# A change to a kernel

A Trainium2 kernel in raw Bass for eight cores. Each change is traced through the code before it is run; then its result is given, and at the end why.

## The inputs

From the reference program:

~~~python
kernel_name = 'mk_sandwich_d1_jaxref_1024_01be95'
def setup_inputs(seed: int = 0):
    np.random.seed(seed)
    _w = jnp.asarray
    def _L0_attn_setup():
        import jax, jax.numpy as jnp
        import numpy as np
        key = jax.random.key(seed)
        k1, k2, k3 = jax.random.split(key, 3)
        N, S, D = (8, 2048, 1024)
        x = jax.random.normal(k1, (N, S, D), dtype=jnp.float32)
        std = np.sqrt(2.0 / D).astype(np.float32)
        w_lhs = jax.random.normal(k2, (1, 1, D), dtype=jnp.float32) * std
        w_rhs = jax.random.normal(k3, (1, 1, D), dtype=jnp.float32) * std
        return {'x': x, 'w_lhs': w_lhs, 'w_rhs': w_rhs}
    _L0_attn_in = _L0_attn_setup()
    def _L0_ffn_setup():
        import jax, jax.numpy as jnp
        import numpy as np
        N_EXPERTS = 8
        TOP_K = 2
        D_MODEL = 1024
        HIDDEN = 4096
        ROUTED_H = 1024
        BATCH, SEQ = (2, 4096)
        key = jax.random.key(seed)
        ks = jax.random.split(key, 8)
        std = 0.02
        return {'x': jax.random.normal(ks[0], (BATCH, SEQ, D_MODEL), dtype=jnp.float32), 'w12': std * jax.random.normal(ks[1], (N_EXPERTS, 2 * ROUTED_H, D_MODEL), dtype=jnp.float32), 'w3': std * jax.random.normal(ks[2], (N_EXPERTS, D_MODEL, ROUTED_H), dtype=jnp.float32), 'shared_w1': std * jax.random.normal(ks[3], (HIDDEN, D_MODEL), dtype=jnp.float32), 'shared_w2': std * jax.random.normal(ks[4], (HIDDEN, D_MODEL), dtype=jnp.float32), 'shared_w3': std * jax.random.normal(ks[5], (D_MODEL, HIDDEN), dtype=jnp.float32), 'router_w': std * jax.random.normal(ks[6], (N_EXPERTS, D_MODEL), dtype=jnp.float32), 'expert_bias': jnp.zeros((N_EXPERTS,), dtype=jnp.float32)}
    _L0_ffn_in = _L0_ffn_setup()
    _d = {
        "L0_attn_x": _L0_attn_in["x"],
        "L0_attn_w_lhs": _L0_attn_in["w_lhs"],
        "L0_attn_w_rhs": _L0_attn_in["w_rhs"],
        "L0_ffn_w12": _L0_ffn_in["w12"],
        "L0_ffn_w3": _L0_ffn_in["w3"],
        "L0_ffn_shared_w1": _L0_ffn_in["shared_w1"],
        "L0_ffn_shared_w2": _L0_ffn_in["shared_w2"],
        "L0_ffn_shared_w3": _L0_ffn_in["shared_w3"],
        "L0_ffn_router_w": _L0_ffn_in["router_w"],
        "L0_ffn_expert_bias": _L0_ffn_in["expert_bias"],
    }
    _x0 = _d["L0_attn_x"]
    _d["L0_attn_x"] = jax.random.normal(jax.random.fold_in(jax.random.key(seed), 1), (8, 2048, 1024), dtype=_x0.dtype)
    del _x0
    return _d
~~~

## The kernel

This version passes the check below. Parts that the changes do not touch are left out, as marked.

~~~python
import numpy as np
import concourse.bass as bass
import concourse.mybir as mybir
from concourse.bass_utils import run_bass_kernel_spmd
F32 = mybir.dt.float32
BF16 = mybir.dt.bfloat16
I32 = mybir.dt.int32
U32 = mybir.dt.uint32
AX = mybir.AxisListType.X
ALU = mybir.AluOpType
ACT = mybir.ActivationFunctionType
P = 128
D = 1024
NCD = D // P
H_SH = 4096
NEXP = 8
RH = 1024
EPS = 1e-5
KB = 1024
NT = 16
T = NT * P
S_PIECES = [3, 3, 3, 3, 3, 3, 3, 3, 3, 3, 2]
UNITS = [[(0, 0), (1, 1)]] + [[(u + 1, (u + 1) % 2)] for u in range(1, 8)] + [[(9, 1), (10, 0)]]
NSU = len(UNITS)
assert sum(S_PIECES) * P == H_SH
DG = D + 2 * NEXP
NB = 16
XS_BLOCKS = NEXP * NB + 2
YS_BLOCKS = 40
NR = 4
NCST = 2 * NR * NEXP + NB + NEXP
def _act_table_idx(nc, set_name):
    from concourse.hw_specs import get_activation_tables
    for idx, name in enumerate(get_activation_tables(nc.m.arch).keys()):
        if name == set_name:
            return idx
    raise KeyError(set_name)
def build_program():
    QB = 512
    NQB = T // QB
    QT_PER_B = QB // P
    nc = bass.Bass("TRN2", target_bir_lowering=False, dynamic_dma_scratch_size=8 * KB)
    x_d = nc.dram_tensor("x", [T, D], F32, kind="ExternalInput").ap()
    wl_d = nc.dram_tensor("wl", [P, NCD], F32, kind="ExternalInput").ap()
    wr_d = nc.dram_tensor("wr", [P, NCD], F32, kind="ExternalInput").ap()
    ws_d = [nc.dram_tensor(f"ws{u}", [P, n * 3 * KB], F32, kind="ExternalInput").ap()
            for u, n in enumerate(S_PIECES)]
    we_d = nc.dram_tensor("we", [2 * NEXP, P, 12 * KB], F32, kind="ExternalInput").ap()
    rwt_d = nc.dram_tensor("rwt", [P, NCD * NEXP], F32, kind="ExternalInput").ap()
    cst_d = nc.dram_tensor("cst", [P, 3 * P + NCST], F32, kind="ExternalInput").ap()
    x2s_d = nc.dram_tensor("x2s", [T, D], F32, kind="Internal").ap()
    xs_d = nc.dram_tensor("xs", [XS_BLOCKS * P, DG // 2], I32, kind="Internal").ap()
    ys_d = nc.dram_tensor("ys", [YS_BLOCKS * P, D], F32, kind="Internal").ap()
    out_d = nc.dram_tensor("out", [T, D], F32, kind="ExternalOutput").ap()
    ARENA_B = 215 * KB
    _arena = nc.alloc_sbuf_tensor("arena0", [P, ARENA_B], mybir.dt.uint8)
    SB_BASE = nc.lookup_mloc(_arena).addr
    def sb_at(name, shape, dtype, off):
        fb = int(np.prod(shape[1:])) * mybir.dt.size(dtype)
        assert 0 <= off and off + fb <= ARENA_B, (name, off)
        return nc.alloc_sbuf_tensor_at(name, shape, dtype, offset=SB_BASE + off)
    a_fm = sb_at("afm", [P, NCD, T], BF16, 0)
    n1_fm = sb_at("n1fm", [P, NCD, T], BF16, 32 * KB)
    n1_tm = [sb_at(f"n1tm{i}", [P, D], BF16, (68 + 2 * i) * KB) for i in range(NT)]
    P_T = [sb_at(f"pt{b}", [P, NT, QB], BF16, (100 + 16 * b) * KB) for b in range(NQB)]
    x_off = [164, 168, 172, 192, 148, 152, 156, 160]
    x_r = [sb_at(f"xr{b}", [P, D], F32, o * KB) for b, o in enumerate(x_off)]
    sq = [sb_at(f"sq{b}", [P, NCD, P], BF16, (176 + 2 * b) * KB) for b in range(2)]
    lnb = [sb_at(f"lnb{b}", [1, 512], F32, o * KB) for b, o in enumerate((180, 182))]
    negb_row = sb_at("negb", [1, T], BF16, 184 * KB)
    zrow = sb_at("zrow", [P, DG // 2], I32, 188 * KB)
    n2_t = sb_at("n2fm", [P, NCD, T], BF16, 0)
    n2_fm = [n2_t[:, c, :] for c in range(NCD)]
    x2t = [sb_at(f"x2t{b}", [P, D], F32, (176 + 4 * b) * KB) for b in range(2)]
    n2_off = [184 * KB, 184 * KB + 2 * DG, 206 * KB] + [100 * KB + 2 * DG * b for b in range(7)]
    n2_buf = [0, 1, 2, 3, 4, 5, 6, 7, 8, 9, 0, 1, 3, 4, 5, 6]
    n2tm = [sb_at(f"n2tm{b}", [P, DG], BF16, o) for b, o in enumerate(n2_off)]
    s_off = [32 * KB, 50 * KB]
    e_off = [68 * KB, 92 * KB]
    s_all = [[sb_at(f"sall_{b}_{n}", [P, n * 3, KB], BF16, s_off[b]) for n in (2, 3)] for b in range(2)]
    s_w12 = [[s_all[b][n - 2][:, 0:2 * n, :].rearrange("p (n k) (c q) -> p n k c q", k=2, q=P)
              for n in (2, 3)] for b in range(2)]
    s_w3 = [[s_all[b][n - 2][:, 2 * n:3 * n, :] for n in (2, 3)] for b in range(2)]
    e_all = [sb_at(f"eall_{h}", [P, 12, KB], BF16, e_off[h]) for h in range(2)]
    e_w12 = [e_all[h][:, 0:8, :].rearrange("p (k c2) (c1 q) -> p k (c2 c1) q", k=2, q=512) for h in range(2)]
    e_w3 = [e_all[h][:, 8:12, :] for h in range(2)]
    acc = [sb_at(f"acc{i}", [P, D], F32, (116 + 4 * i) * KB) for i in range(NT)]
    ffn_off = [180 * KB]
    def sb_ffn(name, shape, dtype):
        o = ffn_off[0]
        ffn_off[0] += (int(np.prod(shape[1:])) * mybir.dt.size(dtype) + 63) // 64 * 64
        return sb_at(name, shape, dtype, o)
    xT = sb_ffn("xT", [P, NCD, P], BF16)
    xst = sb_ffn("xst", [P, DG], BF16)
    G = sb_ffn("G", [P, D], BF16)
    GT = sb_ffn("GT", [P, NCD, P], BF16)
    sg = [sb_ffn(f"sg{b}", [P, 512], F32) for b in range(2)]
    ysb = sb_ffn("ysb", [P, D], F32)
    SG_off = ffn_off[0]
    SG = [[sb_ffn(f"SG{b}_{j}", [P, 512], BF16) for j in range(6)] for b in range(2)]
    SG_end = ffn_off[0]
    rprod, rhot = (sb_at(n, [P, P], F32, (193 * KB + i * 512)) for i, n in enumerate(("rprod", "rhot")))
    NX2 = 4
    x2r = [sb_at(f"x2r{b}", [P, D], F32, (92 + 4 * b) * KB) for b in range(NX2)]
    osb = [sb_at(f"osb{b}", [P, D], F32, (108 + 4 * b) * KB) for b in range(2)]
    pp = SG_off
    def sb_seq(name, shape, dtype):
        nonlocal pp
        t = sb_at(name, shape, dtype, pp)
        fb = int(np.prod(shape[1:])) * mybir.dt.size(dtype)
        pp += (fb + 63) // 64 * 64
        return t
    wlv = sb_seq("wlv", [P, NCD], F32)
    wrv = sb_seq("wrv", [P, NCD], F32)
    wprod = sb_seq("wprod", [P, NCD], F32)
    tinyv = sb_seq("tinyv", [P, 1], F32)
    zf = sb_seq("zf", [P, P], F32)
    mv1 = sb_seq("mv1", [P, 2 * NT], F32)
    ve1, r1, nm1 = (sb_seq(n, [P, NT], F32) for n in ("ve1", "r1", "nm1"))
    assert pp <= 206 * KB and 206 * KB + 2 * DG <= SG_end
    pp = SG_end
    mhalf = sb_seq("mhalf", [P, 1], F32)
    onesb = sb_seq("onesb", [P, P], BF16)
    idnb = sb_seq("idnb", [P, P], BF16)
    ltri = sb_seq("ltri", [P, P], BF16)
    rwt_sb = sb_seq("rwt", [P, NCD, NEXP], BF16)
    RC = NR * NEXP
    csts = sb_seq("csts", [P, NCST], F32)
    biasr, iotaE, thr, base0 = (csts[:, 0:RC], csts[:, RC:2 * RC], csts[:, 2 * RC:2 * RC + NB],
                                csts[:, 2 * RC + NB:NCST])
    sc, vsc, mx8, ixf, E1, E2, tmp, prod = (
        sb_seq(n, [P, RC], F32) for n in ("sc", "vsc", "mx8", "ixf", "E1", "E2", "tmp", "prod"))
    ix8 = sb_seq("ix8", [P, RC], U32)
    M = sb_seq("M", [P, RC], BF16)
    base, cnt8, nb8, inc8, st8, one8, delta = (
        sb_seq(n, [P, NEXP], F32) for n in ("base", "cnt8", "nb8", "inc8", "st8", "one8", "delta"))
    slot = [sb_seq(f"slot{k}", [P, NT], F32) for k in range(2)]
    eF = [sb_seq(f"eF{k}", [P, NT], F32) for k in range(2)]
    idy = [sb_seq(f"idy{k}", [P, NT], U32) for k in range(2)]
    idx = [sb_seq(f"idx{k}", [P, NT], U32) for k in range(2)]
    gate = sb_seq("gate", [P, NEXP], F32)
    gs_i = sb_seq("gs_i", [P, NEXP], I32)
    ge_i = sb_seq("ge_i", [P, NEXP], I32)
    gap_i = sb_seq("gap_i", [P, NEXP], I32)
    shift = sb_seq("shift", [P, NT], F32)
    mvy, mv2 = (sb_seq(n, [P, 2 * NT], F32) for n in ("mvy", "mv2"))
    vey, ry, d2y, ve2, r2, nm2, den = (
        sb_seq(n, [P, NT], F32) for n in ("vey", "ry", "d2y", "ve2", "r2", "nm2", "den"))
    bns = [sb_seq(f"bns{b}", [P, 12], F32) for b in range(2)]
    mv, vpe, rstd, nmr, bnst = mv2, ve2, r2, nm2, bns
    assert pp <= ARENA_B, f"persist overflow {pp}"
    class Ps:
        def __init__(self):
            self.gs = []
        def alloc(self, name, shape, dtype=F32):
            g = nc.psum_tensor(name, shape, dtype)
            h = g.__enter__()
            self.gs.append(g)
            return h
        def close(self):
            for g in reversed(self.gs):
                g.__exit__(None, None, None)
            self.gs = []
# ... lines 164 to 186 left out
    def mksem(name):
        g = nc.semaphore(name)
        h = g.__enter__()
        sem_guards.append(g)
        return h
    names = ("s_c s_w s_cg s_z x20 x21 "
             "pe act dve pool ws0 ws1 we0 we1 "
             "yg0 yg1 yg2 yg3 yk0 yk1 yk2 yk3 xr0 xr1 xr2 xr3 os0 os1 "
             "cr_ha cr_hb cr_h1a cr_h2a cr_h1b cr_h2b cr_sa cr_sb cr_tp cr_gt cr_o cr_of "
             "cr_xp cr_xT cr_xl cr_xf cr_y cr_ys").split()
    names += [f"xl{i}" for i in range(8)]
    names += [f"sct{i}" for i in range(len(n2tm))]
    S = {n: mksem(n) for n in names}
    cnt = {n: 0 for n in names}
    _sem_name = {id(S[n]): n for n in names}
    def inc(s, n=1):
        cnt[_sem_name[id(s)]] += n
        return cnt[_sem_name[id(s)]]
    def cur(s):
        return cnt[_sem_name[id(s)]]
    ops = {"sync": [], "gpsimd": [], "tensor": [], "scalar": [], "vector": []}
    def E(eng, fn, drain=False):
        ops[eng].append((fn, drain))
    def W(eng, s, v):
        E(eng, lambda e, s=s, v=v: e.wait_ge(s, v))
    def dma(eng, out_ap, in_ap, s):
        v = inc(s, 16)
        E(eng, lambda e, o=out_ap, i=in_ap, ss=s: e.dma_start(out=o, in_=i).then_inc(ss, 16))
        return v
    x_tiled = x_d.rearrange("(n p) d -> n p d", p=P)
    x2s_tiled = x2s_d.rearrange("(n p) d -> n p d", p=P)
    xs_z = xs_d.rearrange("(n p) d -> p n d", p=P)
    ys_z = ys_d.rearrange("(n p) (a d) -> p n a d", p=P, d=P)
    out_tiled = out_d.rearrange("(n p) d -> n p d", p=P)
    TBL_LNEXP = _act_table_idx(nc, "natural_log_exp_and_others")
    TBL_SIG = _act_table_idx(nc, "sigmoid_and_others")
    TBL_SILU = _act_table_idx(nc, "silu_and_others")
    def load_table(idx):
        E("scalar", lambda e, idx=idx: e.add_instruction(
            mybir.InstLoadActFuncSet(name=nc.get_next_instruction_name(),
                                     act_func_set_id=idx, ins=[], outs=[])))
    load_table(TBL_LNEXP)
    waited = {}
    def wt(eng, tok):
        if tok is None:
            return
        if tok[0] == "dec":
            E(eng, lambda e: e.wait_ge(S[tok[1]], tok[2]).then_inc(S[tok[1]], -tok[2]))
        elif tok[0] == "peek":
            W(eng, S[tok[1]], tok[2])
        elif waited.get((eng, tok[0]), 0) < tok[1]:
            waited[(eng, tok[0])] = tok[1]
            W(eng, S[tok[0]], tok[1])
    def put(eng, fn, sem, drain=False):
        v = inc(S[sem])
        E(eng, lambda e: fn(e).then_inc(S[sem], 1), drain)
        return (sem, v)
    def give(eng, fn, sem):
        E(eng, lambda e: fn(e).then_inc(S[sem], 1))
    def credit(eng, sem, n=1):
        E(eng, lambda e: e.sem_inc(S[sem], n))
    def mm(out, lhsT, rhs, start, stop):
        return lambda e: e.matmul(out, lhsT, rhs, start=start, stop=stop, skip_group_check=True)
    def load(eng, out, in_, sem):
        return (sem, dma(eng, out, in_, S[sem]))
    def load_s_piece(p):
        n, sl = S_PIECES[p], slot_of[p]
        dma("gpsimd", s_all[sl][n - 2][:, 0:2 * n, :],
            ws_d[p][:, 0:n * 2 * KB].rearrange("p (a b) -> p a b", b=KB), S[f"ws{sl}"])
        dma("gpsimd", s_all[sl][n - 2][:, 2 * n:3 * n, :],
            ws_d[p][:, n * 2 * KB:n * 3 * KB].rearrange("p (a b) -> p a b", b=KB), S[f"ws{sl}"])
        s_loaded[p] = (f"ws{sl}", cur(S[f"ws{sl}"]))
    def load_e_half(k, h):
        for q in range(3):
            dma("gpsimd", e_all[h][:, 4 * q:4 * q + 4, :],
                we_d[2 * k + h, :, 4 * q * KB:(4 * q + 4) * KB].rearrange("p (a b) -> p a b", b=KB),
                S[f"we{h}"])
        e_loaded[(k, h)] = (f"we{h}", cur(S[f"we{h}"]))
    s_loaded, e_loaded = {}, {}
    slot_of = {p: sl for unit in UNITS for p, sl in unit}
    tiles_of = [[(p, sl, j) for p, sl in unit for j in range(S_PIECES[p])] for unit in UNITS]
    def V(fn, drain=True):
        E("vector", fn, drain)
    NXB = len(x_r)
    x_free, x_tok = {}, {}
    def x_load(n, buf):
        wt("sync", x_free.get(buf))
        x_tok[n] = load("sync", x_r[buf][:], x_tiled[n % NT], f"xl{buf}")
    load_table(TBL_LNEXP)
# ... lines 276 to 282 left out
        c_tok = load("sync", t_[:], o_, "s_c")
    for t_, o_ in ((idnb[:], cst_d[:, P:2 * P]), (onesb[:], cst_d[:, 0:P]), (ltri[:], cst_d[:, 2 * P:3 * P]),
                   (rwt_sb[:].rearrange("p c e -> p (c e)"), rwt_d[:, :])):
        cg_tok = load("gpsimd", t_, o_, "s_cg")
    E("vector", lambda e: e.memset(mhalf[:], -0.5))
    E("vector", lambda e: e.memset(tinyv[:], 1e-30))
    E("vector", lambda e: e.memset(zrow[:], 0))
    z_tok = put("vector", lambda e: e.memset(zf[:], 0.0), "dve")
    wt("gpsimd", z_tok)
    wt("scalar", z_tok)
    wt("tensor", cg_tok)
    def moments(src, i, mv_):
        b = i % 2
        V(lambda e: e.bn_stats(bns[b][:, 0:6], src[:, 0:512]), False)
        V(lambda e: e.bn_stats(bns[b][:, 6:12], src[:, 512:1024]))
        V(lambda e: e.bn_aggr(mv_[:, 2 * i:2 * i + 2], bns[b][:]))
    def rsqrt(i, r_, ve_, tok):
        wt("gpsimd", tok)
        return put("gpsimd", lambda e: e.tensor_tensor(r_[:, i:i + 1], ve_[:, i:i + 1], mhalf[:], ALU.pow), "pool")
    r1_tok, n1_tok, tp_tok, n1f_tok, af_tok, sq_tok, brow_tok = {}, {}, {}, {}, {}, {}, {}
    negb_tok, brow_free, lnb_free = {}, {}, {}
# ... lines 304 to 307 left out
    def tile(i):
        return slice(i * P, (i + 1) * P)
    def ln1_stats(i):
        wt("vector", x_tok[i])
        moments(x_r[i % NXB], i, mv1)
        t = put("vector", lambda e: e.tensor_scalar(
            ve1[:, i:i + 1], mv1[:, 2 * i + 1:2 * i + 2], float(EPS), None, ALU.add), "dve")
        r1_tok[i] = rsqrt(i, r1, ve1, t)
    def ln1_apply(i):
        wt("vector", r1_tok[i])
        t = put("vector", lambda e: e.tensor_scalar(
            nm1[:, i:i + 1], mv1[:, 2 * i:2 * i + 1], r1[:, i:i + 1], -1.0, ALU.mult, ALU.mult), "dve")
        wt("scalar", x_tok[i])
        wt("scalar", t)
# ... lines 322 to 325 left out
    def ln1_T(i):
        wt("tensor", n1_tok[i])
        wt("tensor", n1f_tok.get(i - 2))
        for c in range(NCD):
            f = lambda e, c=c: e.transpose(tp[i % 2][:, c, :], n1_tm[i][:, c * P:(c + 1) * P], idnb[:])
            if c == NCD - 1:
                tp_tok[i] = put("tensor", f, "pe")
            else:
                E("tensor", f)
    def ln1_fm(i):
        wt("scalar", tp_tok[i])
        n1f_tok[i] = put("scalar", lambda e: e.activation(n1_fm[:, :, tile(i)], tp[i % 2][:], ACT.Copy), "act")
# ... lines 338 to 370 left out
    def scores(b, it):
        k = ng[0] % 4
        ng[0] += 1
        q = slice(b * QB, (b + 1) * QB)
        wt("tensor", n1f_tok[QT_PER_B * b + QT_PER_B - 1])
        wt("tensor", af_tok[it])
        wt("tensor", stp_free.get(k))
        for c in range(NCD):
            E("tensor", mm(stp[k][:], a_fm[:, c, tile(it)], n1_fm[:, c, q], c == 0, False))
        wt("tensor", negb_tok[b])
        mm_s[0] = put("tensor", mm(stp[k][:], onesb[0:1, :], negb_row[:, q], False, True), "pe")
        to_exp.append((b, it, k, mm_s[0]))
    to_exp = []
    def exps():
        while to_exp:
            exp1(*to_exp.pop(0))
    def exp1(b, it, k, tok):
        wt("scalar", tok)
        exp_tok[b] = stp_free[k] = put("scalar", lambda e: e.activation(P_T[b][:, it, :], stp[k][:], ACT.Exp), "act")
    ready = []
    for s in range(NT + 3):
# ... lines 392 to 407 left out
        for _ in range(2):
            if ready:
                scores(*ready.pop(0))
        if s == NT - 1:
            wt("sync", z_tok)
            for z in range(XS_BLOCKS // 13):
                dma("sync", xs_z[:, z * 13:(z + 1) * 13, :],
                    zrow[:].rearrange("p (o d) -> p o d", o=1).to_broadcast([P, 13, DG // 2]), S["s_z"])
            for z in range(32, YS_BLOCKS):
                dma("sync", ys_z[:, z], zf[:].rearrange("p (a d) -> p a d", a=1).to_broadcast([P, NCD, P]), S["s_z"])
    exps()
    for g in ready:
        scores(*g)
        exps()
    z_done = ("s_z", cur(S["s_z"]))
    av_tok, den_tok, y_free, ry_tok, r2_tok, x2_tok, n2a_tok, tp2_tok, n2_tok, logit_tok = (
        {}, {}, {}, {}, {}, {}, {}, {}, {}, {})
    def av(g):
        b, s = g // QT_PER_B, g % QT_PER_B
        o = g % 2
        wt("tensor", exp_tok[b if g == 0 else NQB - 1])
        wt("tensor", y_free.get(g - 2))
        wt("tensor", brow_free[NQB - 1])
        for it in range(NT):
# ... lines 432 to 436 left out
            if it == NT - 1:
                av_tok[g] = put("tensor", f, "pe")
            else:
                E("tensor", f)
    def y1(g):
        o = g % 2
        s = slice(g, g + 1)
        wt("vector", av_tok[g])
        V(lambda e: e.tensor_copy(den[:, s], denp[o][:]), False)
        moments(avp[o], g, mvy)
        V(lambda e: e.scalar_tensor_tensor(d2y[:, s], den[:, s], float(EPS), den[:, s], ALU.mult, ALU.mult))
        t = put("vector", lambda e: e.tensor_add(vey[:, s], d2y[:, s], mvy[:, 2 * g + 1:2 * g + 2]), "dve")
        ry_tok[g] = rsqrt(g, ry, vey, t)
# ... lines 450 to 502 left out
    RPOS = 128
    def e3(t, n=NEXP):
        return t[:].rearrange("p (i e) -> p i e", e=n)
    def over(t, n):
        return t[:].rearrange("p (o e) -> p o e", o=1).to_broadcast([P, n, NEXP])
# ... lines 508 to 557 left out
    def scatter(i):
        b = n2_buf[i]
        wt("gpsimd", idx_tok[i // NR])
        wt("gpsimd", n2a_tok[i])
        wt("gpsimd", z_done)
        for k in range(2):
            v = inc(S[f"sct{b}"], 16)
            E("gpsimd", lambda e, k=k: e.indirect_dma_start(
                out=xs_d[:, :], out_offset=bass.IndirectOffsetOnAxis(ap=idx[k][:, i:i + 1], axis=0),
                in_=n2tm[b][:].bitcast(I32), in_offset=None).then_inc(S[f"sct{b}"], 16))
        sct[i] = buf_free[b] = (f"sct{b}", v)
    for g in range(4):
# ... lines 570 to 597 left out
    def n2_turn(g):
        if g == NT - 2:
            n2a(NT - 1)
        n2t(g)
        if g == NT - 1:
            for i in range(NT - NR, NT):
                logits(i)
    wt("gpsimd", av_tok[NT - 1])
    load_e_half(0, 0)
    BT, BX = 2, 3
    pair_free = [y_free[NT - 2], y_free[NT - 1]]
    bank_free = [None] * 4
# ... lines 610 to 614 left out
    state = {}
    e_done = {}
    rel = []
    hooks = []
    post = {"u": None}
    def p1(u, tb, j, mid=None):
        pr = grp[0] % 2
        grp[0] += 1
# ... lines 623 to 631 left out
        for k in range(2):
            for c in range(NCD):
                f = mm(hp[pr][k][:], w[:, jl, k, c, :], n2_fm[c][:, q], c == 0, c == NCD - 1)
                if c == NCD - 1:
                    toks.append(put("tensor", f, "pe"))
                else:
                    E("tensor", f)
            if k == 0:
# ... lines 640 to 642 left out
                wt("scalar", toks[0])
                ta = put("scalar", lambda e: e.activation(sg[pr][:], hp[pr][0][:], ACT.Silu), "act")
                for r in rel_act:
                    r(ta)
# ... lines 647 to 651 left out
        wt("vector", SG_free[b])
        tv = put("vector", lambda e: e.tensor_mul(SG[b][j][:], sg[pr][:], hp[pr][1][:]), "dve")
        pair_free[pr] = tv
        last_p1[0] = toks[1]
        if hooks:
            hooks.pop(0)()
        return tv
    rel_act = []
    last_add = [None]
    last_p1 = [None]
    def p2(u, tb, b, ready):
        tiles = tiles_of[u]
        wt("tensor", ready)
        for tt in range(4):
            ti = tb * 4 + tt
            for h in range(2):
                k = banks[bank_i[0] % len(banks)]
                bank_i[0] += 1
                wt("tensor", bank_free[k])
                for j, (piece, sl, jl) in enumerate(tiles):
                    w = s_w3[sl][S_PIECES[piece] - 2]
                    f = mm(ob[k][:], SG[b][j][:, tt * P:(tt + 1) * P], w[:, jl, h * 512:(h + 1) * 512],
                           j == 0, j == len(tiles) - 1)
                    if j == len(tiles) - 1:
                        t = put("tensor", f, "pe")
                    else:
                        E("tensor", f)
                wt("vector", t)
                a = acc[ti][:, h * 512:(h + 1) * 512]
                if u == 0 and ti == NT - 1:
                    wt("vector", x2_tok[NT - 2])
                if u == NSU - 1:
                    wt("vector", yk_tok[ti])
                if u == 0:
                    bank_free[k] = put("vector", lambda e, a=a, k=k: e.tensor_copy(a, ob[k][:]), "dve")
                else:
                    bank_free[k] = put("vector", lambda e, a=a, k=k: e.tensor_add(a, a, ob[k][:]), "dve")
                last_add[0] = bank_free[k]
            if u == NSU - 1:
                final_stats(ti)
        SG_free[b] = t
        return t
    regs = {}
    for eng, et in (("tensor", nc.tensor), ("scalar", nc.scalar), ("vector", nc.vector), ("sync", nc.sync)):
        regs[eng] = [nc.alloc_register(et.engine, f"{n}_{eng}") for n in ("blo", "bhi")]
    def load_regs(eng, lo_ap, hi_ap):
        wt(eng, state["tab"])
        lo, hi = regs[eng]
        E(eng, lambda e: e.reg_load(lo, lo_ap))
        E(eng, lambda e: e.reg_load(hi, hi_ap))
    def loop(eng, body):
# ... lines 703 to 708 left out
        def f(e):
            with e.If_lt(lo, hi):
                with e.Fori(lo, hi) as i:
                    i.min_val, i.max_val = 0, 38
                    reg["i"] = i
                    for fn, dr in inner:
                        fn(e)
                        if dr:
                            e.drain()
        E(eng, f)
    def e_h(half, which):
        for c in range(NCD):
            f = mm(hp[half][which][:], xT[:, c, :], e_w12[half][:, which, c, :], c == 0, c == NCD - 1)
            if c == NCD - 1:
                give("tensor", f, f"cr_h{which + 1}{'ab'[half]}")
            else:
                E("tensor", f)
    def e_T():
        wt("tensor", ("dec", "cr_hb", 1))
        for j in range(NCD):
            f = lambda e, j=j: e.transpose(tps[:, j, :], G[:, j * P:(j + 1) * P], idnb[:])
            if j == NCD - 1:
                give("tensor", f, "cr_tp")
            else:
                E("tensor", f)
    def e_X():
        wt("tensor", ("dec", "cr_xl", 16))
        for c in range(NCD):
            f = lambda e, c=c: e.transpose(xps[:, c, :], xst[:, c * P:(c + 1) * P], idnb[:])
            if c == NCD - 1:
                give("tensor", f, "cr_xp")
            else:
                E("tensor", f)
# ... lines 742 to 752 left out
    def act_h(half):
        wt("scalar", ("dec", f"cr_h1{'ab'[half]}", 1))
        give("scalar", lambda e: e.activation(sg[half][:], hp[half][0][:], ACT.Silu), f"cr_s{'ab'[half]}")
    def act_out():
        wt("scalar", ("dec", "cr_o", 1))
        wt("scalar", ("dec", "cr_ys", 16))
        give("scalar", lambda e: e.activation(ysb[:, 0:512], ob[0][:], ACT.Copy), "cr_y")
        wt("scalar", ("dec", "cr_o", 1))
        give("scalar", lambda e: e.activation(ysb[:, 512:1024], ob[1][:], ACT.Copy), "cr_y")
    def dve_h(half, k):
        ab = "ab"[half]
        wt("vector", ("dec", f"cr_s{ab}", 1))
        wt("vector", ("dec", f"cr_h2{ab}", 1))
        give("vector", lambda e: e.scalar_tensor_tensor(
            G[:, half * 512:(half + 1) * 512], sg[half][:], gate[:, k:k + 1], hp[half][1][:], ALU.mult, ALU.mult),
             f"cr_h{ab}")
    def dve_T():
        wt("vector", ("dec", "cr_tp", 1))
        give("vector", lambda e: e.tensor_copy(GT[:], tps[:]), "cr_gt")
    def dve_X():
        wt("vector", ("dec", "cr_xp", 1))
        V(lambda e: e.drain(), False)
        V(lambda e: e.tensor_copy(gate[:], xst[:, D:DG].bitcast(F32)))
        credit("vector", "cr_xf")
        give("vector", lambda e: e.tensor_copy(xT[:], xps[:]), "cr_xT")
    def expert(k, pending):
        for eng in ("tensor", "scalar", "vector"):
            load_regs(eng, gs_i[0:1, k:k + 1], ge_i[0:1, k:k + 1])
            E(eng, lambda e, eng=eng: e.reg_add(regs[eng][0], regs[eng][0], 1))
        wt("tensor", e_loaded[(k, 0)])
        wt("tensor", ("dec", "cr_xT", 1))
        wt("tensor", pair_free[0])
        e_h(0, 0)
        e_h(0, 1)
        act_h(0)
        dve_h(0, k)
        if pending is not None:
            pending()
        wt("tensor", e_loaded[(k, 1)])
        wt("tensor", pair_free[1])
        e_h(1, 0)
        e_h(1, 1)
        act_h(1)
        dve_h(1, k)
        wt("tensor", bank_free[BX])
        e_X()
        dve_X()
        for b in (BT, 0, 1):
            wt("tensor", bank_free[b])
        credit("tensor", "cr_of")
        def pe_turn(i):
            wt("tensor", ("dec", "cr_xT", 1))
            wt("tensor", ("dec", "cr_ha", 1))
            e_h(0, 0)
            e_T()
            e_h(0, 1)
            e_h(1, 0)
            e_h(1, 1)
            e_X()
            e_S2()
        def act_turn(i):
            act_h(0)
            act_h(1)
            act_out()
        def dve_turn(i):
            dve_T()
            dve_h(0, k)
            dve_h(1, k)
            dve_X()
        loop("tensor", pe_turn)
        loop("scalar", act_turn)
        loop("vector", dve_turn)
        pair_free[0], pair_free[1] = ("dec", "cr_ha", 1), None
        bank_free[0], bank_free[1] = ("dec", "cr_of", 1), None
        bank_free[BT], bank_free[BX] = None, ("peek", "cr_xT", 1)
        grp[0] = 0
        bank_i[0] = 0
    def expert_mid():
        e_T()
        dve_T()
    def expert_end(k):
        e_S2()
        act_out()
        rel.append(lambda t: e_done.__setitem__(k, t))
        rel_act.append(lambda t: e_done.__setitem__((k, "act"), t))
    def r_last():
        load_table(TBL_SIG)
        route_a(NT // NR - 1)
        load_table(TBL_SILU)
        credit("scalar", "cr_ys", 16)
    def r_blocks():
        bank_free[BT] = pos_free[NT // NR - 1]
        bank_free[BX] = n2_tok[NT - 1]
        V(lambda e: e.drain(), False)
        V(lambda e: e.tensor_sub(cnt8[:], base[:], base0))
        V(lambda e: e.tensor_tensor(
            rprod[:].rearrange("p (e k) -> p e k", k=NB),
            cnt8[:].rearrange("p (e o) -> p e o", o=1).to_broadcast([P, NEXP, NB]),
            thr.rearrange("p (o k) -> p o k", o=1).to_broadcast([P, NEXP, NB]), ALU.is_gt))
        V(lambda e: e.reduce_sum(nb8[:], rprod[:].rearrange("p (e k) -> p e k", k=NB), axis=AX))
        V(lambda e: e.tensor_scalar(nb8[:], nb8[:], 1.0, None, ALU.max), False)
        V(lambda e: e.memset(one8[:], 1.0))
        V(lambda e: e.tensor_tensor_scan(inc8[:], one8[:], nb8[:], 0.0, ALU.mult, ALU.add), False)
        V(lambda e: e.tensor_scalar(gap_i[:], nb8[:], -1.0, float(NB), ALU.mult, ALU.add))
        V(lambda e: e.tensor_sub(st8[:], inc8[:], nb8[:]), False)
        V(lambda e: e.tensor_copy(ge_i[:], inc8[:]))
        state["tab"] = put("vector", lambda e: e.tensor_copy(gs_i[:], st8[:]), "dve", drain=True)
    def r_out():
        V(lambda e: e.scalar_tensor_tensor(delta[:], st8[:], float(P), base0, ALU.mult, ALU.subtract))
        for k in range(2):
            V(lambda e, k=k: e.tensor_tensor(
                e3(rhot), iotaE[:, 0:NEXP].rearrange("p (o e) -> p o e", o=1).to_broadcast([P, NT, NEXP]),
                eF[k][:].rearrange("p (i o) -> p i o", o=1).to_broadcast([P, NT, NEXP]), ALU.is_equal))
            V(lambda e: e.tensor_tensor(e3(rprod), e3(rhot), over(delta, NT), ALU.mult))
            V(lambda e: e.reduce_sum(vpe[:], e3(rprod), axis=AX))
            state["idy"] = put("vector", lambda e, k=k: e.tensor_add(idy[k][:], vpe[:], slot[k][:]), "dve", drain=True)
    def blocks_begin():
        for b in buf_free:
            wt("sync", buf_free[b])
        load_regs("sync", gs_i[0:1, 0:1], ge_i[0:1, NEXP - 1:NEXP])
        ends = [nc.alloc_register(nc.sync.engine, f"end{k}") for k in range(NEXP - 1)]
        gaps = [nc.alloc_register(nc.sync.engine, f"gap{k}") for k in range(NEXP - 1)]
        row, past = (nc.alloc_register(nc.sync.engine, n) for n in ("row", "past"))
        for k in range(NEXP - 1):
            E("sync", lambda e, k=k: e.reg_load(ends[k], ge_i[0:1, k:k + 1]))
            E("sync", lambda e, k=k: e.reg_load(gaps[k], gap_i[0:1, k:k + 1]))
        def place(e):
            e.reg_mov(row, ahead)
            for k in range(NEXP - 1):
                e.reg_alu(past, ahead, ends[k], op=ALU.is_ge)
                e.reg_alu(past, past, gaps[k], op=ALU.mult)
                e.reg_add(row, row, past)
        def rows(e):
            r = e.snap(row, min_val=0, max_val=XS_BLOCKS - 1)
            e.dma_start(out=xst[:].bitcast(I32), in_=xs_d[bass.ts(r, P), :]).then_inc(S["cr_xl"], 16)
        ahead = nc.alloc_register(nc.sync.engine, "ahead")
        E("sync", lambda e: e.dma_start(out=xst[:].bitcast(I32), in_=xs_d[0:P, :]).then_inc(S["cr_xl"], 16))
        E("sync", lambda e: e.reg_mov(ahead, 1))
        E("sync", place)
        wt("sync", ("dec", "cr_xf", 1))
        E("sync", rows)
        def sp_turn(i):
            E("sync", lambda e: e.reg_add(ahead, ahead, 1))
            E("sync", place)
            wt("sync", ("dec", "cr_xf", 1))
            E("sync", rows)
            wt("sync", ("dec", "cr_y", 2))
            credit("sync", "cr_of")
            E("sync", lambda e: e.dma_start(out=ys_d[bass.ts(i(), P), :], in_=ysb[:]).then_inc(S["cr_ys"], 16))
        loop("sync", sp_turn)
    def then(*fs):
        def f():
            for g, a in fs:
                g(*a)
        return f
    def e0_load():
        for b in buf_free:
            wt("gpsimd", buf_free[b])
        load_e_half(0, 1)
    hooks += [then((n2_turn, (NT - 2,)), (route_b, (2,)), (scatter, (8,))),
              then((n2_turn, (NT - 1,)), (scatter, (9,))),
              then((r_last, ()), (scatter, (10,))),
              then((ranks, (3,)), (scatter, (11,))),
              then((route_b, (3,)), (r_blocks, ()), (scatter, (12,))),
              then((r_out, ()), (scatter, (13,))),
              then((scatter, (14,)), (scatter, (15,)), (blocks_begin, ()), (e0_load, ()))]
    yk_tok = {}
    def gathers():
        wt("gpsimd", e_done[(NEXP - 1, "act")])
        wt("gpsimd", ("peek", "cr_ys", 16))
        wt("gpsimd", e_done[NEXP - 1])
        wt("gpsimd", last_add[0])
        first = {}
        def gather(i, k):
            s = f"{'yg' if k == 0 else 'yk'}{i % 4}"
            v = inc(S[s], 16)
            E("gpsimd", lambda e: e.indirect_dma_start(
                out=acc[i][:], out_offset=None, in_=ys_d[:, :],
                in_offset=bass.IndirectOffsetOnAxis(ap=idy[k][:, i:i + 1], axis=0),
                compute_op=ALU.add).then_inc(S[s], 16))
            return (s, v)
        for i in range(NT + 2):
            if i < NT:
                first[i] = gather(i, 0)
            if i >= 2:
                wt("gpsimd", first[i - 2])
                wt("gpsimd", yk_tok.get(i - 6))
                yk_tok[i - 2] = gather(i - 2, 1)
    def final_stats(i):
        b = i % 2
        a = acc[i]
        V(lambda e: e.drain(), False)
        V(lambda e: e.bn_stats(bnst[b][:, 0:6], a[:, 0:512]), False)
        V(lambda e: e.bn_stats(bnst[b][:, 6:12], a[:, 512:1024]))
        V(lambda e: e.bn_aggr(mv[:, 2 * i:2 * i + 2], bnst[b][:]))
        t = put("vector", lambda e: e.tensor_scalar(
            vpe[:, i:i + 1], mv[:, 2 * i + 1:2 * i + 2], float(EPS), None, ALU.add), "dve")
        wt("gpsimd", t)
        state[("rstd", i)] = put("gpsimd", lambda e: e.tensor_tensor(
            rstd[:, i:i + 1], vpe[:, i:i + 1], mhalf[:], ALU.pow), "pool")
        if i > 0:
            final_out(i - 1)
        if i == NT - 1:
            final_out(i)
    def x2_load(i):
        if i < NX2:
            wt("sync", e_done[NEXP - 1])
        wt("sync", state.get(("add", i - NX2)))
        state[("x2", i)] = load("sync", x2r[i % NX2][:], x2s_tiled[i, :, :], f"xr{i % NX2}")
    def final_out(i):
        b = i % 2
        wt("vector", state[("rstd", i)])
        V(lambda e: e.tensor_scalar(nmr[:, i:i + 1], mv[:, 2 * i:2 * i + 1], -1.0, None, ALU.mult))
        t = put("vector", lambda e: e.scalar_tensor_tensor(
            nmr[:, i:i + 1], nmr[:, i:i + 1], rstd[:, i:i + 1], shift[:, i:i + 1], ALU.mult, ALU.add), "dve")
        wt("scalar", t)
        wt("scalar", state.get(("out", i - 2)))
        t = put("scalar", lambda e: e.activation(osb[b][:], acc[i][:], ACT.Identity,
                                                 bias=nmr[:, i:i + 1], scale=rstd[:, i:i + 1]), "act")
        wt("gpsimd", t)
        wt("gpsimd", state[("x2", i)])
        state[("add", i)] = put("gpsimd", lambda e: e.tensor_tensor(
            osb[b][:], osb[b][:], x2r[i % NX2][:], ALU.add), "pool")
        wt("sync", state[("add", i)])
        state[("out", i)] = load("sync", out_tiled[i, :, :], osb[b][:], f"os{b}")
        if i + NX2 < NT:
            x2_load(i + NX2)
    pending = None
    for u in range(NSU):
        nt = len(tiles_of[u])
        for tb in range(4):
            b = nblk[0] % 2
            for j in range(nt):
                k = u - 1 if j == 0 and tb == 0 and u >= 1 else None
                before_e0 = u == 0 and tb == 3 and j == nt - 1
                if before_e0:
                    wt("tensor", bank_free[BX])
                    e_X()
                tok = p1(u, tb, j, None if k is None else expert_mid)
                if before_e0:
                    dve_X()
                if k is not None:
                    expert_end(k)
                    if k + 1 < NEXP:
                        state["next_e"] = k + 1
                elif state.get("next_e") is not None:
                    k = state.pop("next_e")
                    wt("gpsimd", e_done[k - 1])
                    load_e_half(k, 0)
                    load_e_half(k, 1)
                    load_s_piece(UNITS[u + 1][0][0])
                if j == min(1, tb) and pending is not None:
                    pending()
                    pending = None
                if u == NEXP and tb == 0 and j == 1:
                    gathers()
                    for i in range(NX2):
                        x2_load(i)
            def pend(u=u, tb=tb, b=b, tok=tok):
                t = p2(u, tb, b, tok)
                if tb == 3 and u == 0:
                    wt("gpsimd", t)
                    load_s_piece(UNITS[1][0][0])
                if tb == 3 and u == NSU - 2:
                    wt("gpsimd", t)
                    load_s_piece(UNITS[-1][1][0])
            pending = pend
            nblk[0] += 1
        if u == 0:
            banks[:] = [0, 1, 2, 3]
        if u < NEXP:
            expert(u, pending)
            pending = None
    pending()
    for i in (NT - 2, NT - 1):
        wt("sync", state[("out", i)])
    with nc.Block() as block:
        def emit(eng, name):
            for f, dr in ops[name]:
                f(eng)
                if dr:
                    eng.drain()
        @block.sync
        def _(eng):
            emit(eng, "sync")
        @block.gpsimd
        def _(eng):
            emit(eng, "gpsimd")
        @block.tensor
        def _(eng):
            emit(eng, "tensor")
        @block.scalar
        def _(eng):
            emit(eng, "scalar")
        @block.vector
        def _(eng):
            emit(eng, "vector")
    for g in reversed(sem_guards):
        g.__exit__(None, None, None)
    return nc
def _tiles(w12, w3, n):
    a = w12.reshape(2, n, P, NCD, P).transpose(4, 1, 0, 3, 2).reshape(P, n * 2 * D)
    b = w3.T.reshape(n, P, D).transpose(1, 0, 2).reshape(P, n * D)
    return np.ascontiguousarray(np.concatenate([a, b], axis=1))
def _prep_inputs(L0_attn_x, L0_attn_w_lhs, L0_attn_w_rhs, L0_ffn_w12, L0_ffn_w3,
# ... lines 1058 to 1080 left out
    bias = np.tile(f(L0_ffn_expert_bias).reshape(1, NEXP), (P, NR))
    ones = np.ones((P, P), np.float32)
    iota = np.tile(np.arange(NEXP, dtype=np.float32), (P, NR))
    thr = np.tile(np.arange(NB, dtype=np.float32) * P, (P, 1))
    base = np.tile(np.arange(NEXP, dtype=np.float32) * (NB * P), (P, 1))
# ... lines 1086 to 1092 left out
def kernel(L0_attn_x, L0_attn_w_lhs, L0_attn_w_rhs, L0_ffn_w12, L0_ffn_w3,
           L0_ffn_shared_w1, L0_ffn_shared_w2, L0_ffn_shared_w3,
           L0_ffn_router_w, L0_ffn_expert_bias):
    in_maps = _prep_inputs(L0_attn_x, L0_attn_w_lhs, L0_attn_w_rhs, L0_ffn_w12,
                           L0_ffn_w3, L0_ffn_shared_w1, L0_ffn_shared_w2,
                           L0_ffn_shared_w3, L0_ffn_router_w, L0_ffn_expert_bias)
    nc = build_program()
    res = run_bass_kernel_spmd(nc, in_maps, core_ids=list(range(len(in_maps))))
    return np.stack([np.asarray(r["out"], dtype=np.float32) for r in res.results])
~~~

## The check

Each version is built for the chip and then run in the instruction-level simulator with its race detector on. The run must end, and the outputs must be finite and agree with the reference within bounds. A version can fail by a data race, a semaphore race, a deadlock, NaN or inf, wrong values, a read of memory that it has not written, or a refusal by the build. The simulator fills memory that was never written with NaN and refuses most reads of bytes that still belong to an earlier tile.

## Change 1, to the kernel above

~~~diff
--- before.py
+++ after.py
@@ -20,7 +20,8 @@
 NT = 16
 T = NT * P
 S_PIECES = [3, 3, 3, 3, 3, 3, 3, 3, 3, 3, 2]
-UNITS = [[(0, 0), (1, 1)]] + [[(u + 1, (u + 1) % 2)] for u in range(1, 8)] + [[(9, 1), (10, 0)]]
+UNITS = [[(u, u % 2)] for u in range(9)] + [[(9, 1), (10, 0)]]
+NPRE = 2
 NSU = len(UNITS)
 assert sum(S_PIECES) * P == H_SH
 DG = D + 2 * NEXP
@@ -72,7 +73,7 @@
     n2_t = sb_at("n2fm", [P, NCD, T], BF16, 0)
     n2_fm = [n2_t[:, c, :] for c in range(NCD)]
     x2t = [sb_at(f"x2t{b}", [P, D], F32, (176 + 4 * b) * KB) for b in range(2)]
-    n2_off = [184 * KB, 184 * KB + 2 * DG, 206 * KB] + [100 * KB + 2 * DG * b for b in range(7)]
+    n2_off = [184 * KB, 184 * KB + 2 * DG, 204 * KB] + [100 * KB + 2 * DG * b for b in range(7)]
     n2_buf = [0, 1, 2, 3, 4, 5, 6, 7, 8, 9, 0, 1, 3, 4, 5, 6]
     n2tm = [sb_at(f"n2tm{b}", [P, DG], BF16, o) for b, o in enumerate(n2_off)]
     s_off = [32 * KB, 50 * KB]
@@ -97,12 +98,12 @@
     sg = [sb_ffn(f"sg{b}", [P, 512], F32) for b in range(2)]
     ysb = sb_ffn("ysb", [P, D], F32)
     SG_off = ffn_off[0]
-    SG = [[sb_ffn(f"SG{b}_{j}", [P, 512], BF16) for j in range(6)] for b in range(2)]
+    SG = [[sb_ffn(f"SG{b}_{j}", [P, 512], BF16) for j in range(5)] for b in range(2)]
     SG_end = ffn_off[0]
     rprod, rhot = (sb_at(n, [P, P], F32, (193 * KB + i * 512)) for i, n in enumerate(("rprod", "rhot")))
-    NX2 = 4
-    x2r = [sb_at(f"x2r{b}", [P, D], F32, (92 + 4 * b) * KB) for b in range(NX2)]
-    osb = [sb_at(f"osb{b}", [P, D], F32, (108 + 4 * b) * KB) for b in range(2)]
+    NX2 = 8
+    x2r = [sb_at(f"x2r{b}", [P, D], F32, (68 + 4 * b) * KB) for b in range(NX2)]
+    osb = [sb_at(f"osb{b}", [P, D], F32, (100 + 4 * b) * KB) for b in range(4)]
     pp = SG_off
     def sb_seq(name, shape, dtype):
         nonlocal pp
@@ -117,7 +118,7 @@
     zf = sb_seq("zf", [P, P], F32)
     mv1 = sb_seq("mv1", [P, 2 * NT], F32)
     ve1, r1, nm1 = (sb_seq(n, [P, NT], F32) for n in ("ve1", "r1", "nm1"))
-    assert pp <= 206 * KB and 206 * KB + 2 * DG <= SG_end
+    assert pp <= 204 * KB and 204 * KB + 2 * DG <= SG_end
     pp = SG_end
     mhalf = sb_seq("mhalf", [P, 1], F32)
     onesb = sb_seq("onesb", [P, P], BF16)
@@ -136,6 +137,7 @@
         sb_seq(n, [P, NEXP], F32) for n in ("base", "cnt8", "nb8", "inc8", "st8", "one8", "delta"))
     slot = [sb_seq(f"slot{k}", [P, NT], F32) for k in range(2)]
     eF = [sb_seq(f"eF{k}", [P, NT], F32) for k in range(2)]
+    ysl = [sb_seq(f"ysl{k}", [P, NT], F32) for k in range(2)]
     idy = [sb_seq(f"idy{k}", [P, NT], U32) for k in range(2)]
     idx = [sb_seq(f"idx{k}", [P, NT], U32) for k in range(2)]
     gate = sb_seq("gate", [P, NEXP], F32)
@@ -191,7 +193,7 @@
         return h
     names = ("s_c s_w s_cg s_z x20 x21 "
              "pe act dve pool ws0 ws1 we0 we1 "
-             "yg0 yg1 yg2 yg3 yk0 yk1 yk2 yk3 xr0 xr1 xr2 xr3 os0 os1 "
+             "ya0 ya1 ya2 ya3 yk0 yk1 yk2 yk3 xr0 xr1 xr2 xr3 xr4 xr5 xr6 xr7 os0 os1 os2 os3 "
              "cr_ha cr_hb cr_h1a cr_h2a cr_h1b cr_h2b cr_sa cr_sb cr_tp cr_gt cr_o cr_of "
              "cr_xp cr_xT cr_xl cr_xf cr_y cr_ys").split()
     names += [f"xl{i}" for i in range(8)]
@@ -657,7 +659,7 @@
             hooks.pop(0)()
         return tv
     rel_act = []
-    last_add = [None]
+    add_tok = {}
     last_p1 = [None]
     def p2(u, tb, b, ready):
         tiles = tiles_of[u]
@@ -686,8 +688,10 @@
                     bank_free[k] = put("vector", lambda e, a=a, k=k: e.tensor_copy(a, ob[k][:]), "dve")
                 else:
                     bank_free[k] = put("vector", lambda e, a=a, k=k: e.tensor_add(a, a, ob[k][:]), "dve")
-                last_add[0] = bank_free[k]
-            if u == NSU - 1:
+                add_tok[(u, ti)] = bank_free[k]
+            if u == NSU - 1 and tb < 3:
+                hooks.append(lambda ti=ti: final_stats(ti))
+            elif u == NSU - 1:
                 final_stats(ti)
         SG_free[b] = t
         return t
@@ -865,7 +869,10 @@
                 eF[k][:].rearrange("p (i o) -> p i o", o=1).to_broadcast([P, NT, NEXP]), ALU.is_equal))
             V(lambda e: e.tensor_tensor(e3(rprod), e3(rhot), over(delta, NT), ALU.mult))
             V(lambda e: e.reduce_sum(vpe[:], e3(rprod), axis=AX))
-            state["idy"] = put("vector", lambda e, k=k: e.tensor_add(idy[k][:], vpe[:], slot[k][:]), "dve", drain=True)
+            V(lambda e, k=k: e.tensor_add(ysl[k][:], vpe[:], slot[k][:]))
+        for k, op in enumerate((ALU.min, ALU.max)):
+            state["idy"] = put("vector", lambda e, k=k, op=op: e.tensor_tensor(
+                idy[k][:], ysl[0][:], ysl[1][:], op), "dve")
     def blocks_begin():
         for b in buf_free:
             wt("sync", buf_free[b])
@@ -909,6 +916,9 @@
         for b in buf_free:
             wt("gpsimd", buf_free[b])
         load_e_half(0, 1)
+    def next_s_load():
+        wt("gpsimd", state["slot"])
+        load_s_piece(UNITS[NPRE][0][0])
     hooks += [then((n2_turn, (NT - 2,)), (route_b, (2,)), (scatter, (8,))),
               then((n2_turn, (NT - 1,)), (scatter, (9,))),
               then((r_last, ()), (scatter, (10,))),
@@ -916,28 +926,32 @@
               then((route_b, (3,)), (r_blocks, ()), (scatter, (12,))),
               then((r_out, ()), (scatter, (13,))),
               then((scatter, (14,)), (scatter, (15,)), (blocks_begin, ()), (e0_load, ()))]
-    yk_tok = {}
-    def gathers():
-        wt("gpsimd", e_done[(NEXP - 1, "act")])
-        wt("gpsimd", ("peek", "cr_ys", 16))
-        wt("gpsimd", e_done[NEXP - 1])
-        wt("gpsimd", last_add[0])
-        first = {}
-        def gather(i, k):
-            s = f"{'yg' if k == 0 else 'yk'}{i % 4}"
-            v = inc(S[s], 16)
-            E("gpsimd", lambda e: e.indirect_dma_start(
-                out=acc[i][:], out_offset=None, in_=ys_d[:, :],
-                in_offset=bass.IndirectOffsetOnAxis(ap=idy[k][:, i:i + 1], axis=0),
-                compute_op=ALU.add).then_inc(S[s], 16))
-            return (s, v)
-        for i in range(NT + 2):
-            if i < NT:
-                first[i] = gather(i, 0)
-            if i >= 2:
-                wt("gpsimd", first[i - 2])
-                wt("gpsimd", yk_tok.get(i - 6))
-                yk_tok[i - 2] = gather(i - 2, 1)
+    hooks += [then() for _ in range(6)] + [next_s_load]
+    ya_tok, yk_tok = {}, {}
+    def gather(i, k):
+        s = f"{'ya' if k == 0 else 'yk'}{i % 4}"
+        v = inc(S[s], 16)
+        E("gpsimd", lambda e: e.indirect_dma_start(
+            out=acc[i][:], out_offset=None, in_=ys_d[:, :],
+            in_offset=bass.IndirectOffsetOnAxis(ap=idy[k][:, i:i + 1], axis=0),
+            compute_op=ALU.add).then_inc(S[s], 16))
+        return (s, v)
+    def gather_lower(i):
+        if i == 0:
+            wt("gpsimd", state["idy"])
+            wt("gpsimd", e_done[(NEXP - 2, "act")])
+            wt("gpsimd", ("peek", "cr_ys", 16))
+        wt("gpsimd", add_tok[(NSU - 2, i)])
+        wt("gpsimd", ya_tok.get(i - 4))
+        ya_tok[i] = gather(i, 0)
+    def gather_upper(i):
+        if i == 0:
+            wt("gpsimd", e_done[(NEXP - 1, "act")])
+            wt("gpsimd", ("peek", "cr_ys", 16))
+            wt("gpsimd", e_done[NEXP - 1])
+        wt("gpsimd", ya_tok[i])
+        wt("gpsimd", yk_tok.get(i - 4))
+        yk_tok[i] = gather(i, 1)
     def final_stats(i):
         b = i % 2
         a = acc[i]
@@ -957,16 +971,17 @@
     def x2_load(i):
         if i < NX2:
             wt("sync", e_done[NEXP - 1])
+            wt("sync", yk_tok[i])
         wt("sync", state.get(("add", i - NX2)))
         state[("x2", i)] = load("sync", x2r[i % NX2][:], x2s_tiled[i, :, :], f"xr{i % NX2}")
     def final_out(i):
-        b = i % 2
+        b = i % 4
         wt("vector", state[("rstd", i)])
         V(lambda e: e.tensor_scalar(nmr[:, i:i + 1], mv[:, 2 * i:2 * i + 1], -1.0, None, ALU.mult))
         t = put("vector", lambda e: e.scalar_tensor_tensor(
             nmr[:, i:i + 1], nmr[:, i:i + 1], rstd[:, i:i + 1], shift[:, i:i + 1], ALU.mult, ALU.add), "dve")
         wt("scalar", t)
-        wt("scalar", state.get(("out", i - 2)))
+        wt("scalar", state.get(("out", i - 4)))
         t = put("scalar", lambda e: e.activation(osb[b][:], acc[i][:], ACT.Identity,
                                                  bias=nmr[:, i:i + 1], scale=rstd[:, i:i + 1]), "act")
         wt("gpsimd", t)
@@ -983,8 +998,8 @@
         for tb in range(4):
             b = nblk[0] % 2
             for j in range(nt):
-                k = u - 1 if j == 0 and tb == 0 and u >= 1 else None
-                before_e0 = u == 0 and tb == 3 and j == nt - 1
+                k = u - NPRE if j == 0 and tb == 0 and u >= NPRE else None
+                before_e0 = u == NPRE - 1 and tb == 3 and j == nt - 1
                 if before_e0:
                     wt("tensor", bank_free[BX])
                     e_X()
@@ -1004,27 +1019,34 @@
                 if j == min(1, tb) and pending is not None:
                     pending()
                     pending = None
-                if u == NEXP and tb == 0 and j == 1:
-                    gathers()
+                    if u == NSU - 2 and tb > 0:
+                        for i in range(4 * tb - 4, 4 * tb):
+                            gather_lower(i)
+                if u == NSU - 1 and tb == 0 and j == 1:
+                    for i in range(NT):
+                        gather_upper(i)
                     for i in range(NX2):
                         x2_load(i)
             def pend(u=u, tb=tb, b=b, tok=tok):
                 t = p2(u, tb, b, tok)
-                if tb == 3 and u == 0:
-                    wt("gpsimd", t)
-                    load_s_piece(UNITS[1][0][0])
+                if tb == 3 and u < NPRE - 1:
+                    state["slot"] = t
                 if tb == 3 and u == NSU - 2:
+                    for i in range(12, 16):
+                        gather_lower(i)
                     wt("gpsimd", t)
                     load_s_piece(UNITS[-1][1][0])
             pending = pend
             nblk[0] += 1
-        if u == 0:
+        if u == NPRE - 1:
             banks[:] = [0, 1, 2, 3]
-        if u < NEXP:
-            expert(u, pending)
+        if u >= NPRE - 1 and u < NSU - 1:
+            expert(u - NPRE + 1, pending)
             pending = None
+    while hooks:
+        hooks.pop(0)()
     pending()
-    for i in (NT - 2, NT - 1):
+    for i in range(NT - 4, NT):
         wt("sync", state[("out", i)])
     with nc.Block() as block:
         def emit(eng, name):
~~~

### Trace

1. The diff, in order.
- `UNITS` becomes ten units: u=0..8 hold piece u in slot u%2, and u=9 holds (9,1),(10,0). `NPRE = 2` is new.
- `n2_off[2]` moves from 206 to 204 KiB, and `SG` shrinks to 2×5 tiles.
- `x2r` becomes 8 buffers at 68..100 KiB, and `osb` 4 buffers at 100..116 KiB. The assert follows.
- `ysl` and semaphores ya*, xr4-7, os2-3 are added; yg* go.
- `last_add` becomes `add_tok`; `final_stats` goes through hooks for tb<3 of the last unit.
- `r_out` writes `ysl`, then min and max into `idy`.
- `next_s_load` and six empty hooks are added.
- `gathers` splits into `gather_lower` and `gather_upper`.
- `x2_load` waits on `yk_tok`; `final_out` uses i%4.
- The main loop shifts experts by `NPRE`, drains the hooks and waits for the last four stores.

2. Space. From 180 KiB = 184320: xT 2048, xst 2112, G 2048, GT 2048, sg 4096, ysb 4096, so `SG_off` = 200768. Ten SG tiles give `SG_end` = 211008. n2tm[2] is 208896..210976, inside the assert. The sequence wlv..nm1 takes 1088 bytes, ending at 201856, below 208896. Persistent tiles start 2048 bytes earlier and gain 128. It fits.

3. SG indices. The widest unit is u=9 with 3+2 = 5 tiles, so j ≤ 4. n2tm[2] starts 8128 bytes into SG, the last 64 bytes of SG1_2, and runs through SG1_4. The old placement began at SG1_3. Does the first SG1_2 write follow the scatter of buffer 2? The initial `SG_free` and lines 647-651 are left out, so this cannot be judged.

4. Hook schedule. Unit 0 makes 12 `p1` calls, popping hooks 0..11. Unit 1 tb=0 j=0 pops hook 12, then `pending()` runs `pend` for (0,3) and sets `state["slot"]`. Unit 1 j=1 pops hook 13, `next_s_load`, which finds that key. It loads piece 2 into slot 0, after unit 0's last matmul. The initial load of pieces 0 and 1 is in left-out lines.

5. Expert pairing. `expert(u - NPRE + 1, ...)` runs 0..7 for u=1..8; `expert_end(u - NPRE)` runs 0..7 for u=2..9. At u=2 j=1 next_e=1 loads expert 1 and piece 3; at u=8 it loads expert 7 and piece 9. Slot (u+1)%2 was last read by unit u-1; `e_done[k-1]` comes from a later p1, and the Trainium skill on TensorE states that matmuls complete in program order. `before_e0` is now u=1, tb=3, j=2, and `cr_xT` is still consumed first in `expert(0)`. Banks widen just before that expert, as needed for bank 3's xps use. This closes.

6. `r_out`. Each `ysl` add drains before the min. The min and max write idy[0] and idy[1] from fp32 to U32, the same output type as the old add. `gather_lower` waits on `state["idy"]`, the later token on the in-order vector engine. The two experts of a token are distinct and compacted starts rise with the expert index, so the smaller slot belongs to expert ≤ 6. Lower rows are complete once expert 6's last block is stored.

7. Accumulation into acc. For tile i: `add_tok[(8, i)]`, then lower gather, then `wt("gpsimd", ya_tok[i])`, then upper gather, then unit 9's add after `yk_tok[ti]`. The skill warns that accumulating DMAs must be kept apart by semaphore; each pair here has the wait. Four ya semaphores recycle after `ya_tok.get(i - 4)`, so no two flights share one.

8. x2r and osb. They now cover e_all[0] too. `x2_load(i)` for i<8 waits `e_done[7]`, set by the p1 of u=9 j=1 just before the call, and PE order covers both halves. osb follows vector work after `yk_tok`, hence after `e_done[7]`. Reuse waits `add` at i-8 and `out` at i-4. Ordered.

9. Final stats. `p2(9,0)` at tb=1 j=1 appends four hooks; j=2,3,4 pop three and the next tb pops the fourth. The closing `while hooks` runs before the last `pending()`. Order stays ascending, so `final_out(i-1)` always has its token.

10. Deadlock. On gpsimd, expert 7's weights and piece 9 are issued at u=8 tb=0 j=1, before any lower gather. `gather_lower(12..15)` waits for adds inside expert 7's `pending`, which need no later gpsimd work. Piece 10 follows and is needed only at u=9 j=3. No cycle appears.

11. The new early use of cr_ys. `gather_lower(0)` waits `e_done[(NEXP - 2, "act")]`, then `("peek", "cr_ys", 16)`. The peek is `W(eng, ...)`, a plain wait on 16. `act_out` runs `("dec", "cr_ys", 16)` on scalar, and sync's ys store adds 16. After expert 6's last `act_out` the value is 0; its store makes it 16. In the old code no decrement followed expert 7, so the peek was final.

12. Does anything order this peek against the next decrement? `gather_lower(0)` is issued at u=8, tb=1, j=1. Expert 7's first `act_out` comes in its loop or in `expert_end(7)`, and decrements 16 to 0. Scalar reaches it through `cr_o`, from tensor. Tensor's gpsimd waits before that are `e_loaded[(7,0)]`, `e_loaded[(7,1)]` and piece loads, all issued before the peek. Vector does not wait on `ya_tok` there, and sync's loop waits only `cr_xf` and `cr_y`. The printed lines show no edge from the peek to the decrement.

13. Consequence. If gpsimd is late, expert 7's decrement may take the value to 0 and a later store's 16 meets the wait. Two different increments can meet it, and a decrement is unordered with it. The data would still be right, since either store follows expert 6's, but the semaphore relation is unordered on every schedule. Expert 7's ys stores also overlap lower gathers in time, though the rows named differ.

14. Weighing. Layout, hooks and accumulation close on printed lines; weights close but for left-out lines such as the initial load of pieces 0 and 1. SG1_2 against n2tm[2] rests on unseen lines. The peek on `cr_ys` in `gather_lower(0)` against scalar's later decrement stands open, so a semaphore race is the expected first failure.

Verdict before the run: it fails with a semaphore race (chance of passing: 33 in 100).

### Result

The version failed with a semaphore race.

~~~text
SemaphoreRace: Activation (I-8368) decrements semaphore 151:cr_ys from 16 to 0 and is not ordered after Pool (I-804)'s wait for it >= 16, which this update can make false again: on hardware the wait may pass before that, after it, or never.
~~~

## Trying a fix

Steps 12 and 13 found it: Pool (I-804) is the `("peek", "cr_ys", 16)` in `gather_lower(0)`, Activation (I-8368) a decrement in expert 7's `act_out`. Scalar must wait for `ya_tok[0]`, issued behind the peek, before expert 7's scalar loop; `expert_end(7)` follows it.

~~~diff
--- before.py
+++ after.py
@@ -825,4 +825,6 @@
             dve_X()
         loop("tensor", pe_turn)
+        if k == NEXP - 1:
+            wt("scalar", ya_tok[0])
         loop("scalar", act_turn)
         loop("vector", dve_turn)
~~~

The gather's full 16 on `ya0` can arrive only after Pool passed the peek, so every decrement of expert 7, and each store behind it, comes later. The gather needs expert 6's last store and `add_tok[(8, 0)]`, neither of which needs this scalar wait, so no cycle appears. Two risks remain: the detector may object to lower gathers of `ys_d` beside expert 7's stores, and `SG1_2` over `n2tm[2]` rests on left-out lines. Chance of passing: 77 in 100.

The patched version passed the check.

The pass confirms that the wait on `ya_tok[0]` removes the race, and the check found no deadlock or second fault behind it; the patched version was not run on a chip. The patch cures the fault. It orders slightly more than the peek needs: Scalar waits until tile 0's lower gather has landed before expert 7's loop, while passing the peek would be enough. The peek in `gather_upper(0)` needs no mending, since no decrement follows it.

## Why change 1 failed

The rule comes from the message: a decrement must be ordered after every wait that it can make false again. Before the change, `gathers` peeked only after `e_done[(NEXP - 1, "act")]`. No decrement follows expert 7's last one, so the count of 16 stayed.

On a chip the code points to a late wait, not bad data. Each 16 that Pool could meet follows expert 6's store. The message's "or never" disagrees with the code here, since the last 16 is never taken away and expert 7 needs no lower gather. That makes it a checker objection, not run on a chip.

The trace in hindsight. The verdict before the run was right. Steps 11 and 12 decided it and hold: the early peek, the later decrement on Scalar, and no edge between them. Step 13's claim that the data stay right also follows from the printed lines. Step 3 rested on left-out lines; the patched version keeps that placement of `n2tm[2]` over `SG1_2` and passed, so the check found no fault there. Step 10's finding of no cycle agrees with that run, which ended.

To carry over. When a non-consuming wait on a semaphore that is decremented in rounds is added or moved, check that every later decrement is ordered after it, for example by having the decrementing engine wait for a token that is issued behind the wait and is never decremented.
